# A change to a kernel

A Trainium2 kernel in raw Bass. Each change is traced through the code before it is run; then its result is given, and at the end why.

## The inputs

From the reference program:

~~~python
kernel_name = 'mk_flamingo_gated_d1_seqx_r4_7540d6'
~~~

The reference program's inputs, by name, type and shape:

~~~text
x: float32 [64, 128, 512]
ctx_512: float32 [64, 128, 128]
g_xattn: float32 [1]
g_ffn: float32 [1]
L0_ffn_Wr: float32 [512, 32]
L0_ffn_Wg: float32 [32, 512, 352]
L0_ffn_Wu: float32 [32, 512, 352]
L0_ffn_Wd: float32 [32, 352, 512]
L0_ffn_Wsg: float32 [512, 1408]
L0_ffn_Wsu: float32 [512, 1408]
L0_ffn_Wsd: float32 [1408, 512]
L0_ffn_Wse: float32 [512, 1]
~~~

## The kernel

This version passes the check below. Parts that the changes do not touch are left out, as marked.

~~~python
import concourse.bass as bass
from concourse import mybir
from contextlib import ExitStack
F32 = mybir.dt.float32
F32R = mybir.dt.float32r
U32 = mybir.dt.uint32
I32 = mybir.dt.int32
ALU = mybir.AluOpType
ACT = mybir.ActivationFunctionType
AX = mybir.AxisListType
NB, S, E = 64, 128, 512
NH, NKV, D = 32, 8, 16
G = NH // NKV
KC = E // 128
TOK = NB * S
NE, TOPK, CAP = 32, 4, 64
FE, FS = 352, 1408
FC = FS // 128
EPS = 1e-5
NC = 4
ROW = E + 2 * TOPK
TILE = 512
NT = TOK // TILE
TB = TILE // S
NPAIR = NE // 2
FEC = [(0, 128), (128, 128), (256, FE - 256)]
WCH = FS // (NB // 2)
def wait(eng, sem, value):
    if not isinstance(value, int) or value > 0:
        eng.wait_ge(sem, value)
def alone(eng, sem):
    eng.sem_inc(sem, 1)
class Count:
    def __init__(self, sem):
        self.sem, self.at, self.base, self.turn = sem, 0, 0, 0
    def inc(self, ins, n=1):
        self.at += n
        ins.then_inc(self.sem, n)
    def value(self):
        return self.base + self.at + self.turn
    def wait(self, eng):
        eng.wait_ge(self.sem, self.value())
# ... lines 43 to 50 left out
    def n(self):
        return 2 * self.pair + self.off
# ... lines 53 to 61 left out
def build(nc, x, ctx_in, g_xattn, g_ffn, Wr, Wg, Wu, Wd, Wsg, Wsu, Wsd, Wse, out):
    x_t = x
    out_rows = out.rearrange("b s e -> (b s) e")
    xn_dram = nc.dram_tensor("xn_rows", (TOK + 1, ROW), F32, kind="Internal").ap()
    xT_dram = nc.dram_tensor("xn_cols", (KC, 128, TOK), F32, kind="Internal").ap()
    stack = ExitStack()
    with stack:
        def maker(scope):
            def sb(name, shape, dt=F32):
                return scope.enter_context(nc.sbuf_tensor(name, shape, dt))
            def ps(name, shape, dt=F32):
                return scope.enter_context(nc.psum_tensor(name, shape, dt))
            def sem(name):
                return scope.enter_context(nc.semaphore(name))
            return sb, ps, sem
        sb, _, sem = maker(stack)
        ident = sb("ident", [128, 128])
# ... lines 79 to 86 left out
        WORK = TOK // 4
# ... lines 88 to 92 left out
        with ExitStack() as scope:
# ... lines 94 to 101 left out
            qt = [sb(f"qt{i}", [128, NC, G * 128], F32R) for i in range(2)]
            kt = [sb(f"kt{i}", [128, NC, 2 * 128], F32R) for i in range(2)]
            probs = [sb(f"probs{i}", [128, 2 * 512]) for i in range(4)]
            ot_sb = [sb(f"ot_sb{i}", [128, 512]) for i in range(2)]
            o_sb = sb("o_sb", [128, E])
            rec = sb("rec", [128, 16])
            x2 = [sb(f"x2_{i}", [128, E]) for i in range(2)]
# ... lines 109 to 113 left out
            st1, st2 = sb("st1", [128, 6]), sb("st2", [128, 6])
            mv1 = [sb(f"mv1_{i}", [128, 2]) for i in range(2)]
            mv2 = [sb(f"mv2_{i}", [128, 2]) for i in range(2)]
            ve1, rs1 = sb("ve1", [128, 1]), sb("rs1", [128, 1])
            ve2, rs2 = sb("ve2", [128, 1]), sb("rs2", [128, 1])
            mhalf = sb("mhalf", [128, 1])
            lg = [sb(f"lg{i}", [128, NE + 1]) for i in range(2)]
            v8 = [sb(f"v8_{i}", [128, 8]) for i in range(2)]
            i8 = sb("i8", [128, 8], U32)
            iota_e = sb("iota_e", [128, NE])
            idx_f = [sb(f"idx_f{i}", [128, TOPK]) for i in range(2)]
            is_top = [sb(f"is_top{i}", [128, TOPK, NE]) for i in range(2)]
            two_sum = sb("two_sum", [128, 2, NE])
            one_sum = sb("one_sum", [128, NE])
            gx, gf = sb("gx", [128, 1]), sb("gf", [128, 1])
            key_of = sb("key_of", [128, NB])
# ... lines 130 to 134 left out
            p_pv = ps("p_pv", [128, 512])
            p_ot = ps("p_ot", [128, 512])
# ... lines 137 to 146 left out
            spare_d, spare_p, spare_s = sem("spare_d"), sem("spare_p"), sem("spare_s")
# ... lines 148 to 150 left out
            rs1_done, rs2_done, qraw_done = sem("rs1_done"), sem("rs2_done"), sem("qraw_done")
            top_done, kept = sem("top_done"), sem("kept")
            stat1, stat2 = sem("stat1"), sem("stat2")
            ks_done, qs_done, xn_done = sem("ks_done"), sem("qs_done"), sem("xn_done")
            pool_chain, dve_chain = sem("pool_chain"), sem("dve_chain")
            tq_mm, k_mm, p1_mm, p2_mm = sem("tq_mm"), sem("k_mm"), sem("p1_mm"), sem("p2_mm")
            pv_mm, ot_mm, mt_mm = sem("pv_mm"), sem("ot_mm"), sem("mt_mm")
            xnT_mm, lg_mm = sem("xnT_mm"), sem("lg_mm")
            max_done, exp_done, tq_done = sem("max_done"), sem("exp_done"), sem("tq_done")
            kt_done, pv_done, mt_done = sem("kt_done"), sem("pv_done"), sem("mt_done")
            ot_done, x2_done, xnT_done, lg_done = sem("ot_done"), sem("x2_done"), sem("xnT_done"), sem("lg_done")
            FIRST, LAST = 7, 61
            def iterations(eng, body, count=None):
                for b in range(FIRST):
                    body(Batch((b - 1) // 2, b - 2 * ((b - 1) // 2)))
                start = count.at if count else 0
                with eng.Fori((FIRST - 1) // 2, (LAST - 1) // 2) as pair:
                    if count:
                        count.turn = (pair - (FIRST - 1) // 2) * count.per_turn
                    body(Batch(pair, 1))
                    body(Batch(pair, 2))
                if count:
                    assert count.at - start == count.per_turn, count.at - start
                    count.turn = 0
                    count.at = start + count.per_turn * ((LAST - FIRST) // 2)
                for b in range(LAST, NB + 4):
                    body(Batch((b - 1) // 2, b - 2 * ((b - 1) // 2)))
            def weights_load(B):
                return B.off == 1 and (not isinstance(B.pair, int) or 0 <= B.pair < NB // 2)
            def weights_split(B):
                return B.off == 2 and (not isinstance(B.pair, int) or 0 <= B.pair < NB // 2)
            def w_cols(tensor, pair):
                return tensor[:, :, :, :].rearrange("p w k n -> p (w k) n")[:, :, bass.ts(pair, WCH)]
            block = scope.enter_context(nc.Block())
            @block.sync
            def _(sp):
# ... lines 187 to 196 left out
                def body(B):
                    if isinstance(B.n, int) and B.n == 0:
                        load_in(B)
                        load_in(B + 1)
                        load_in(B + 2)
                    for c in range(NC):
                        b, h = (B - 1, 1) if c == 0 else (B, 0)
                        if c % 2 == 0 and b.ok:
                            wait(sp, mt_done, 2 * b.n + h + 1)
                            sp.dma_start(qt[b.par][0:65:64, 2 * h:2 * h + 2, :].bitcast(F32),
                                         mt[h][:, :].bitcast(F32)).then_inc(mrow_in[h], 16)
                        if c == 0:
                            if (B - 1).ok:
                                wait(sp, x2_done, (B - 1).n - 1)
                                sp.dma_start(xres[(B - 1).par][:, :], x_t[(B - 1).n]).then_inc(xres_in[(B - 1).par], 16)
                            if (B - 3).ok:
                                b = B - 3
                                wait(sp, xn_done, b.n + 1)
                                sp.dma_start(xn_dram[bass.ts(b.n, 128), 0:E], xn[b.par][:, :]).then_inc(xn_out[b.par], 16)
                        if c == 1:
                            if B.ok:
                                wait(sp, pv_mm, 2 * (B.n - 1))
                                if isinstance(B.n, int) and B.n < 2:
                                    sp.wait_ge(pads, 4)
                                sp.dma_start(vals[B.par][:, :, 0:D], ctx_in[B.n].rearrange("t (g d) -> t g d", d=D)).then_inc(v_in[B.par], 16)
                            if (B - 3).ok:
                                b = B - 3
                                wait(sp, xnT_done, b.n + 1)
                                alone(sp, spare_s)
                                sp.dma_start(xT_dram[:, :, bass.ts(b.n, 128)].rearrange("k p t -> p k t"), xnT[b.par][:, :, :]).then_inc(xnT_out[b.par], 16)
                        if c == 2 and (B + 3).ok:
                            load_in(B + 3)
                        if c == 2 and (B - 2).ok:
                            b = B - 2
                            wait(sp, x2_done, b.n + 1)
                            sp.dma_start(out_rows[bass.ts(b.n, 128), :], x2[b.par][:, :]).then_inc(x2_out[b.par], 16)
                    if weights_load(B):
                        wait(sp, wlo_done, B.pair)
                        alone(sp, spare_s)
                        for w, src in enumerate((Wsg, Wsu)):
                            sp.dma_start(wst[:, w, :, :], src.rearrange("(k p) n -> p k n", p=128)[:, :, bass.ts(B.pair, WCH)]).then_inc(wst_in, 16)
                    if isinstance(B.n, int) and B.n == LAST:
                        for i in range(2):
                            sp.wait_ge(xnT_out[i], 32)
                        sp.dma_start(x_first[:, :, :], xT_dram[:, :, 0:TILE].rearrange("k p t -> p k t")).then_inc(x_first_in, 16)
# ... lines 242 to 247 left out
            def _(pool):
# ... lines 249 to 254 left out
                nc.gpsimd.iota(iota_e[:, :], pattern=[[1, NE]], base=0, channel_multiplier=0,
                               allow_small_or_imprecise_dtypes=True).then_inc(id0, 1)
                pool.wait_ge(id0, 3)
                nc.gpsimd.iota(key_of[:, :], pattern=[[-S, NB]], base=TOK, channel_multiplier=-1,
                               allow_small_or_imprecise_dtypes=True).then_inc(id0, 1)
                pool.wait_ge(id0, 4)
                pool.wait_ge(pads, 8)
                chain = Count(pool_chain)
                def inverse_root(b, stat, mv, ve, rs, used, done):
                    pool.wait_ge(stat, b.n + 1)
                    alone(pool, spare_p)
                    chain.inc(nc.gpsimd.tensor_scalar(ve[:, :], mv[b.par][:, 1:2], EPS, None, ALU.add))
                    chain.wait(pool)
                    wait(pool, used, b.n)
                    alone(pool, spare_p)
                    nc.gpsimd.tensor_tensor(rs[:, :], ve[:, :], mhalf[:, :], ALU.pow).then_inc(done, 1)
                def k_stacks(b):
                    pool.wait_ge(kv_in[b.par], 16 * (b.half + 1))
                    wait(pool, k_mm, b.n)
                    alone(pool, spare_p)
                    kin = kv[b.par][:, :].rearrange("p (g d) -> p g d", d=D)
                    nc.gpsimd.tensor_scalar(ks[:, :, 16:32].bitcast(F32R), kin, 1.0, 0.0, ALU.mult, ALU.add)
                    chain.inc(nc.gpsimd.tensor_scalar(ks[:, :, 48:64].bitcast(F32R), kin, 1.0, 0.0, ALU.mult, ALU.add))
                    chain.wait(pool)
                    nc.gpsimd.tensor_tensor(ks[:, :, 32:48], kin, ks[:, :, 16:32], ALU.subtract).then_inc(ks_done, 1)
                def q_stacks(b):
                    pool.wait_ge(qraw_done, b.n + 1)
                    wait(pool, tq_mm, 4 * (b.n - 1))
                    alone(pool, spare_p)
                    def stack(part, g2):
                        return qs[b.par][:, :, :, g2, 16 * part:16 * part + 16]
                    def heads(g2):
                        return qraw[b.par][:, :].rearrange("p (c g i d) -> p c g i d", g=2, i=G, d=D)[:, :, g2, :, :]
                    for part in (1, 2):
                        for g2 in range(2):
                            last = nc.gpsimd.tensor_scalar(stack(part, g2).bitcast(F32R), heads(g2), 1.0, 0.0, ALU.mult, ALU.add)
                    chain.inc(last)
                    chain.wait(pool)
                    for g2 in range(2):
                        last = nc.gpsimd.tensor_tensor(stack(3, g2), heads(g2), stack(1, g2), ALU.subtract)
                    last.then_inc(qs_done, 1)
                def take_top(b):
                    pool.wait_ge(top_done, b.n + 1)
                    alone(pool, spare_p)
                    nc.gpsimd.tensor_copy(top_val[:, bass.ts(b.n, TOPK)], v8[b.par][:, 0:TOPK])
                    nc.gpsimd.tensor_copy(gate_z[:, bass.ts(b.n, 1)], lg[b.par][:, NE:NE + 1])
                    nc.gpsimd.tensor_copy(top_idx[:, bass.ts(b.n, TOPK)], idx_f[b.par][:, :])
                    nc.gpsimd.tensor_tensor(two_sum[:, :, :], is_top[b.par][:, 0:2, :], is_top[b.par][:, 2:4, :], ALU.add).then_inc(kept, 1)
                    pool.wait_ge(kept, b.n + 1)
                    alone(pool, spare_p)
                    chain.inc(nc.gpsimd.tensor_tensor(one_sum[:, :], two_sum[:, 0, :], two_sum[:, 1, :], ALU.add))
                    chain.wait(pool)
                    alone(pool, spare_p)
                    nc.gpsimd.tensor_tensor(chosen[:, bass.ts(b.n, 1), :].rearrange("p a e -> p (a e)"), one_sum[:, :],
                                            key_of[:, bass.ts(b.n, 1)].to_broadcast([128, NE]), ALU.mult)
                def body(B):
                    if isinstance(B.n, int) and B.n == 0:
                        inverse_root(B, stat1, mv1, ve1, rs1, qraw_done, rs1_done)
                        k_stacks(B)
                        q_stacks(B)
                        inverse_root(B + 1, stat1, mv1, ve1, rs1, qraw_done, rs1_done)
                    if (B + 1).ok:
                        k_stacks(B + 1)
                        q_stacks(B + 1)
                    if (B - 5).ok:
                        take_top(B - 5)
                    if (B + 2).ok:
                        inverse_root(B + 2, stat1, mv1, ve1, rs1, qraw_done, rs1_done)
                    if (B - 2).ok:
                        inverse_root(B - 2, stat2, mv2, ve2, rs2, xn_done, rs2_done)
                    if weights_split(B):
                        pool.wait_ge(whi_done, B.pair + 1)
                        alone(pool, spare_p)
                        nc.gpsimd.tensor_tensor(w_cols(wgu_l, B.pair), wst_cols, w_cols(wgu_h, B.pair).bitcast(F32), ALU.subtract).then_inc(wlo_done, 1)
                chain.per_turn = 2 * (1 + 1 + 1 + 1 + 1)
                iterations(pool, body, chain)
                take_top(Batch((NB - 2) // 2, 1))
            @block.scalar
            def _(act):
                act.wait_ge(g_in, 32)
                nc.scalar.activation(tanh_x[:, :], gx[:, :], ACT.Tanh).then_inc(tanh_done, 1)
                nc.scalar.activation(tanh_f[:, :], gf[:, :], ACT.Tanh).then_inc(tanh_done, 1)
                act.wait_ge(pads, 8)
                def k_evac(b):
                    act.wait_ge(k_mm, b.n + 1)
                    wait(act, p2_mm, 4 * (b.n - 1))
                    nc.scalar.activation(kt[b.par][0:64, :, 0:128], p_pv[0:64, :].rearrange("p (c t) -> p c t", c=NC), ACT.Copy)
                    nc.scalar.activation(kt[b.par][64:128, :, 128:256], p_pv[64:128, :].rearrange("p (c t) -> p c t", c=NC),
                                         ACT.Copy).then_inc(kt_done, 1)
                def q_evac(b, c):
                    act.wait_ge(tq_mm, 4 * b.n + c + 1)
                    wait(act, p2_mm, 4 * (b.n - 2) + c + 1)
                    nc.scalar.activation(qt[b.par][:, c, :], p_tq[:, :], ACT.Copy).then_inc(tq_done, 1)
                def pv_evac(b, s):
                    act.wait_ge(pv_mm, 2 * b.n + s + 1)
                    wait(act, ot_mm, 2 * (b.n - 1) + s + 1)
                    nc.scalar.activation(ot_sb[s][:, :], p_pv[:, :], ACT.Copy).then_inc(pv_done, 1)
                def body(B):
                    if isinstance(B.n, int) and B.n == 0:
                        k_evac(B)
                        q_evac(B, 0)
                    for c in range(NC):
                        b = B - 1
                        if b.ok:
                            act.wait_ge(p2_mm, 4 * b.n + c + 1)
                            wait(act, pv_mm, 2 * (b.n - 1) + c // 2 + 1)
                            nc.scalar.activation(probs[c][:, :], p_exp[:, :, :].rearrange("p a b -> p (a b)"), ACT.Exp,
                                                 scale=float(D) ** -0.5).then_inc(exp_done, 1)
                        b, h = (B - 1, 1) if c == 0 else (B, 0)
                        if c % 2 == 0 and b.ok:
                            act.wait_ge(mt_mm, 2 * b.n + h + 1)
                            wait(act, mrow_in[h], 16 * b.n)
                            nc.scalar.activation(mt[h][:, :], p_mt[:, :], ACT.Copy).then_inc(mt_done, 1)
                        if c == 1 and (B - 3).ok:
                            b = B - 3
                            act.wait_ge(xnT_mm, b.n + 1)
                            wait(act, xnT_out[b.par], 16 * b.half)
                            wait(act, lg_mm, b.n - 1)
                            nc.scalar.activation(xnT[b.par][:, :, :].rearrange("p k t -> p (k t)"), p_pv[:, :], ACT.Copy).then_inc(xnT_done, 1)
                        if c == 0 and (B - 2).ok:
                            pv_evac(B - 2, 1)
                        if c == 2 and (B - 1).ok:
                            pv_evac(B - 1, 0)
                        if c == 3 and (B + 1).ok:
                            k_evac(B + 1)
                        if c < 3 and B.ok:
                            q_evac(B, c + 1)
                        if c == 3 and (B + 1).ok:
                            q_evac(B + 1, 0)
                    if weights_split(B):
                        act.wait_ge(wst_in, 32 * (B.pair + 1))
                        nc.scalar.activation(w_cols(wgu_h, B.pair), wst_cols, ACT.Copy).then_inc(whi_done, 1)
                iterations(act, body)
            @block.vector
            def _(dve):
                for i in range(2):
                    nc.vector.memset(vals[i][:, :, 16:32], 0.0).then_inc(pads, 1)
                dve.wait_ge(pads, 2)
                for i in range(2):
# ... lines 394 to 405 left out
                def stats(source, st):
                    chain.inc(nc.vector.bn_stats(st[:, :], source))
                    return chain.value()
                def aggregate(b, st, count, mv, done):
                    dve.wait_ge(dve_chain, count)
                    alone(dve, spare_d)
                    nc.vector.bn_aggr(mv[b.par][:, :], st[:, :]).then_inc(done, 1)
                def stats_x(b):
                    dve.wait_ge(x_in[b.par], 16 * (b.half + 1))
                    return stats(xs[b.par][:, :], st1)
                def layer_norm(b, source, mv, rs, ready, target, done):
                    dve.wait_ge(ready, b.n + 1)
                    nc.vector.tensor_scalar(target[b.par][:, :], source[b.par][:, :], mv[b.par][:, 0:1], rs[:, 0:1],
                                            ALU.subtract, ALU.mult).then_inc(done, 1)
                def norm_x(b):
                    wait(dve, qs_done, b.n - 1)
                    layer_norm(b, xs, mv1, rs1, rs1_done, qraw, qraw_done)
                def p_out():
                    return p_ot[:, :].rearrange("p (i q r) -> p i q r", i=G, q=4)
                def invert_sums(b, s):
                    dve.wait_ge(ot_mm, 2 * b.n + s + 1)
                    chain.inc(nc.vector.reciprocal(rec[:, :].rearrange("p (i q) -> p i q", i=G), p_out()[:, :, :, D]))
                    return chain.value()
                def normalise(b, s, count):
                    dve.wait_ge(dve_chain, count)
                    if s == 0:
                        wait(dve, x2_done, b.n)
                    ov = o_sb[:, 256 * s:256 * s + 256].rearrange("p (q i d) -> p i q d", q=4, i=G)
                    rv = rec[:, :].rearrange("p (i q) -> p i q", i=G).unsqueeze(3).to_broadcast([128, G, 4, D])
                    nc.vector.tensor_tensor(ov, p_out()[:, :, :, 0:D], rv, ALU.mult).then_inc(ot_done, 1)
                def body(B):
                    if isinstance(B.n, int) and B.n == 0:
                        aggregate(B, st1, stats_x(B), mv1, stat1)
                        norm_x(B)
                        aggregate(B + 1, st1, stats_x(B + 1), mv1, stat1)
                    for c in range(NC):
                        if c == 2 and (B - 2).ok:
                            b = B - 2
                            dve.wait_ge(ot_done, 2 * b.n + 2)
                            dve.wait_ge(xres_in[b.par], 16 * (b.half + 1))
                            wait(dve, x2_out[b.par], 16 * b.half)
                            nc.vector.scalar_tensor_tensor(x2[b.par][:, :], o_sb[:, :], tanh_x[:, 0:1], xres[b.par][:, :],
                                                           ALU.mult, ALU.add).then_inc(x2_done, 1)
                        if c == 2 and (B - 4).ok:
                            b = B - 4
                            dve.wait_ge(lg_mm, b.n + 1)
                            wait(dve, kept, b.n - 1)
                            nc.vector.tensor_copy(lg[b.par][:, :], p_ot[:, 0:NE + 1]).then_inc(lg_done, 1)
                        if c == 1:
                            if (B - 2).ok:
                                inverted = invert_sums(B - 2, 1)
                            if (B + 2).ok:
                                aggregate(B + 2, st1, x_stats, mv1, stat1)
                            if (B - 2).ok:
                                normalise(B - 2, 1, inverted)
                        if c == 2 and (B - 2).ok:
                            dve.wait_ge(x2_done, (B - 2).n + 1)
                            x2_stats = stats(x2[B.par][:, :], st2)
                        if B.ok:
                            dve.wait_ge(p1_mm, 4 * B.n + c + 1)
                            if c % 2 == 0:
                                wait(dve, mt_mm, 2 * (B.n - 1) + c // 2 + 1)
                            nc.vector.tensor_reduce(negmax[c // 2][:, :].rearrange("p (g c i) -> p c i g", g=2, c=2)[:, c % 2, :, :],
                                                    p_max[:, :, :].rearrange("p a (h g t) -> p (a h) g t", g=2, t=128),
                                                    AX.X, ALU.max, negate=True).then_inc(max_done, 1)
                        if c == 0:
                            if (B + 1).ok:
                                norm_x(B + 1)
                            if (B + 2).ok:
                                x_stats = stats_x(B + 2)
                        if c == 2 and (B - 4).ok:
                            dve.wait_ge(lg_done, (B - 4).n + 1)
                            alone(dve, spare_d)
                            chain.inc(nc.vector.max(v8[B.par][:, :], lg[B.par][:, 0:NE]))
                            top_count = chain.value()
                        if c == 2 and (B - 2).ok:
                            aggregate(B - 2, st2, x2_stats, mv2, stat2)
                        if c == 2 and (B - 4).ok:
                            dve.wait_ge(dve_chain, top_count)
                            alone(dve, spare_d)
                            chain.inc(nc.vector.max_index(i8[:, :], v8[B.par][:, :], lg[B.par][:, 0:NE]))
                            top_count = chain.value()
                        if c == 3 and (B - 4).ok:
                            dve.wait_ge(dve_chain, top_count)
                            alone(dve, spare_d)
                            chain.inc(nc.vector.tensor_copy(idx_f[B.par][:, :], i8[:, 0:TOPK]))
                            top_count = chain.value()
                        if c == 3 and (B - 1).ok:
                            normalise(B - 1, 0, invert_sums(B - 1, 0))
                        if c == 3 and (B - 2).ok:
                            b = B - 2
                            wait(dve, xnT_mm, b.n - 1)
                            wait(dve, xn_out[b.par], 16 * b.half)
                            layer_norm(b, x2, mv2, rs2, rs2_done, xn, xn_done)
                        if c == 3 and (B - 4).ok:
                            dve.wait_ge(dve_chain, top_count)
                            alone(dve, spare_d)
                            nc.vector.tensor_tensor(is_top[B.par][:, :, :], iota_e[:, :].unsqueeze(1).to_broadcast([128, TOPK, NE]),
                                                    idx_f[B.par][:, :].unsqueeze(2).to_broadcast([128, TOPK, NE]), ALU.is_equal).then_inc(top_done, 1)
                chain.per_turn = 2 * (1 + 1 + 1 + 1 + 1 + 2)
                iterations(dve, body, chain)
            @block.tensor
            def _(pe):
                pe.wait_ge(consts, 1)
                pe.wait_ge(wr_in, 32)
                pe.wait_ge(pads, 8)
                mm, tr = nc.tensor.matmul, nc.tensor.transpose
                def k_cols(b):
                    pe.wait_ge(ks_done, b.n + 1)
                    wait(pe, pv_done, 2 * b.n - 3)
                    for c in range(NC):
                        last = tr(p_pv[:, 128 * c:128 * c + 128], ks[:, 2 * c:2 * c + 2, :].rearrange("p g r -> p (g r)"), ident[:, :])
                    last.then_inc(k_mm, 1)
# ... lines 519 to 524 left out
                def pv(b, s):
                    pe.wait_ge(exp_done, 4 * b.n + 2 * s + 2)
                    if s == 0:
                        pe.wait_ge(v_in[b.par], 16 * (b.half + 1))
                    wait(pe, pv_done, 2 * b.n + s)
                    if s == 1 and (b + 2).ok:
                        pe.wait_ge(kt_done, b.n + 3)
                    if s == 0 and (b - 2).ok:
                        pe.wait_ge(xnT_done, b.n - 1)
                    for q in range(4):
                        g = 4 * s + q
                        last = mm(p_pv[32 * q:32 * q + 32, :], vals[b.par][:, g, :],
                                  probs[2 * s + q // 2][:, 512 * (q % 2):512 * (q % 2) + 512], start=True, stop=True)
                    last.then_inc(pv_mm, 1)
                def o_cols(b, s):
                    pe.wait_ge(pv_done, 2 * b.n + s + 1)
                    wait(pe, ot_done, 2 * b.n + s)
                    if s == 0 and (b - 3).ok:
                        pe.wait_ge(lg_done, b.n - 2)
                    for i in range(G):
                        last = tr(p_ot[:, 128 * i:128 * i + 128], ot_sb[s][:, 128 * i:128 * i + 128], ident[:, :])
                    last.then_inc(ot_mm, 1)
                def body(B):
                    if isinstance(B.n, int) and B.n == 0:
                        k_cols(B)
                        q_cols(B, 0)
                    for c in range(NC):
# ... lines 552 to 560 left out
                        if c == 1 and (B - 3).ok:
                            b = B - 3
                            pe.wait_ge(xn_done, b.n + 1)
                            pe.wait_ge(pv_done, 2 * b.n + (4 if (b + 1).ok else 2))
                            wait(pe, xnT_done, b.n)
                            for k in range(KC):
                                last = tr(p_pv[:, 128 * k:128 * k + 128], xn[b.par][:, 128 * k:128 * k + 128], ident[:, :])
                            last.then_inc(xnT_mm, 1)
                        if c == 3 and (B + 1).ok:
                            k_cols(B + 1)
                        if c == 2 and (B - 1).ok:
                            pv(B - 1, 0)
                        if c == 2 and (B - 4).ok:
                            b = B - 4
                            pe.wait_ge(xnT_done, b.n + 1)
                            pe.wait_ge(ot_done, 2 * b.n + 6 if (b + 2).ok else 2 * NB)
                            wait(pe, lg_done, b.n)
                            for k in range(KC):
                                last = mm(p_ot[:, 0:NE + 1], xnT[b.par][:, k, :], wr[:, k, :], start=(k == 0), stop=(k == KC - 1))
                            last.then_inc(lg_mm, 1)
                        if c == 0 and (B - 2).ok:
                            pv(B - 2, 1)
                        if c == 1 and (B - 2).ok:
                            o_cols(B - 2, 1)
                        if c == 3 and (B - 1).ok:
                            o_cols(B - 1, 0)
                        b, h = (B - 1, 1) if c == 0 else (B, 0)
                        if c % 2 == 0 and b.ok:
                            pe.wait_ge(max_done, 4 * b.n + 2 * h + 2)
                            wait(pe, mt_done, 2 * b.n + h)
                            last = tr(p_mt[:, :], negmax[h][:, :], ident[:, :])
                            last.then_inc(mt_mm, 1)
                        if c < 3 and B.ok:
                            q_cols(B, c + 1)
# ... lines 595 to 605 left out
        with ExitStack() as scope:
# ... lines 607 to 654 left out
            ND = len(down_pieces)
# ... lines 656 to 678 left out
            LOOP = (2, NT - 2)
# ... lines 680 to 1029 left out
def hr(pair, f):
    return pair[f % 2]
_INS = ['x', 'ctx_512', 'g_xattn', 'g_ffn', 'L0_ffn_Wr', 'L0_ffn_Wg', 'L0_ffn_Wu', 'L0_ffn_Wd', 'L0_ffn_Wsg', 'L0_ffn_Wsu',
        'L0_ffn_Wsd', 'L0_ffn_Wse']
_OUTS = [((NB, S, E), 'float32')]
def kernel(**inputs):
# ... lines 1036 to 1041 left out
    for name in _INS:
        a = _np.ascontiguousarray(inputs[name])
        arrays[f"in_{name}_dram"] = a
        args.append(nc.dram_tensor(f"in_{name}_dram", a.shape, _mybir.dt.from_np(a.dtype), kind="ExternalInput").ap())
    for i, (shape, dtype) in enumerate(_OUTS):
        dt = _mybir.dt.from_np(_np.dtype(dtype))
        args.append(nc.dram_tensor(f"out_{i}_dram", shape, dt, kind="ExternalOutput").ap())
# ... lines 1049 to 1053 left out
~~~

## The check

Each version is built for the chip and then run in the instruction-level simulator with its race detector on. The run must end, and the outputs must be finite and agree with the reference within bounds. A version can fail by a data race, a semaphore race, a deadlock, NaN or inf, wrong values, a read of memory that it has not written, or a refusal by the build. The simulator fills memory that was never written with NaN and refuses most reads of bytes that still belong to an earlier tile.

## Change 1, to the kernel above

~~~diff
--- before.py
+++ after.py
@@ -102,7 +102,7 @@
             qt = [sb(f"qt{i}", [128, NC, G * 128], F32R) for i in range(2)]
             kt = [sb(f"kt{i}", [128, NC, 2 * 128], F32R) for i in range(2)]
             probs = [sb(f"probs{i}", [128, 2 * 512]) for i in range(4)]
-            ot_sb = [sb(f"ot_sb{i}", [128, 512]) for i in range(2)]
+            turned = [sb(f"turned{i}", [128, 16, 32]) for i in range(2)]
             o_sb = sb("o_sb", [128, E])
             rec = sb("rec", [128, 16])
             x2 = [sb(f"x2_{i}", [128, E]) for i in range(2)]
@@ -123,6 +123,7 @@
             iota_e = sb("iota_e", [128, NE])
             idx_f = [sb(f"idx_f{i}", [128, TOPK]) for i in range(2)]
             is_top = [sb(f"is_top{i}", [128, TOPK, NE]) for i in range(2)]
+            nm1, nm2 = sb("nm1", [128, 1]), sb("nm2", [128, 1])
             two_sum = sb("two_sum", [128, 2, NE])
             one_sum = sb("one_sum", [128, NE])
             gx, gf = sb("gx", [128, 1]), sb("gf", [128, 1])
@@ -154,7 +155,7 @@
             ks_done, qs_done, xn_done = sem("ks_done"), sem("qs_done"), sem("xn_done")
             pool_chain, dve_chain = sem("pool_chain"), sem("dve_chain")
             tq_mm, k_mm, p1_mm, p2_mm = sem("tq_mm"), sem("k_mm"), sem("p1_mm"), sem("p2_mm")
-            pv_mm, ot_mm, mt_mm = sem("pv_mm"), sem("ot_mm"), sem("mt_mm")
+            pv_mm, mt_mm = sem("pv_mm"), sem("mt_mm")
             xnT_mm, lg_mm = sem("xnT_mm"), sem("lg_mm")
             max_done, exp_done, tq_done = sem("max_done"), sem("exp_done"), sem("tq_done")
             kt_done, pv_done, mt_done = sem("kt_done"), sem("pv_done"), sem("mt_done")
@@ -209,10 +210,6 @@
                             if (B - 1).ok:
                                 wait(sp, x2_done, (B - 1).n - 1)
                                 sp.dma_start(xres[(B - 1).par][:, :], x_t[(B - 1).n]).then_inc(xres_in[(B - 1).par], 16)
-                            if (B - 3).ok:
-                                b = B - 3
-                                wait(sp, xn_done, b.n + 1)
-                                sp.dma_start(xn_dram[bass.ts(b.n, 128), 0:E], xn[b.par][:, :]).then_inc(xn_out[b.par], 16)
                         if c == 1:
                             if B.ok:
                                 wait(sp, pv_mm, 2 * (B.n - 1))
@@ -230,6 +227,10 @@
                             b = B - 2
                             wait(sp, x2_done, b.n + 1)
                             sp.dma_start(out_rows[bass.ts(b.n, 128), :], x2[b.par][:, :]).then_inc(x2_out[b.par], 16)
+                    if (B - 3).ok:
+                        b = B - 3
+                        wait(sp, xn_done, b.n + 1)
+                        sp.dma_start(xn_dram[bass.ts(b.n, 128), 0:E], xn[b.par][:, :]).then_inc(xn_out[b.par], 16)
                     if weights_load(B):
                         wait(sp, wlo_done, B.pair)
                         alone(sp, spare_s)
@@ -260,14 +261,17 @@
                 pool.wait_ge(id0, 4)
                 pool.wait_ge(pads, 8)
                 chain = Count(pool_chain)
-                def inverse_root(b, stat, mv, ve, rs, used, done):
+                def inverse_root(b, stat, mv, ve, rs, nm, used, done):
                     pool.wait_ge(stat, b.n + 1)
                     alone(pool, spare_p)
                     chain.inc(nc.gpsimd.tensor_scalar(ve[:, :], mv[b.par][:, 1:2], EPS, None, ALU.add))
                     chain.wait(pool)
                     wait(pool, used, b.n)
                     alone(pool, spare_p)
-                    nc.gpsimd.tensor_tensor(rs[:, :], ve[:, :], mhalf[:, :], ALU.pow).then_inc(done, 1)
+                    chain.inc(nc.gpsimd.tensor_tensor(rs[:, :], ve[:, :], mhalf[:, :], ALU.pow))
+                    chain.wait(pool)
+                    alone(pool, spare_p)
+                    nc.gpsimd.tensor_scalar(nm[:, :], mv[b.par][:, 0:1], rs[:, 0:1], -1.0, ALU.mult, ALU.mult).then_inc(done, 1)
                 def k_stacks(b):
                     pool.wait_ge(kv_in[b.par], 16 * (b.half + 1))
                     wait(pool, k_mm, b.n)
@@ -309,25 +313,26 @@
                                             key_of[:, bass.ts(b.n, 1)].to_broadcast([128, NE]), ALU.mult)
                 def body(B):
                     if isinstance(B.n, int) and B.n == 0:
-                        inverse_root(B, stat1, mv1, ve1, rs1, qraw_done, rs1_done)
+                        inverse_root(B, stat1, mv1, ve1, rs1, nm1, qraw_done, rs1_done)
                         k_stacks(B)
                         q_stacks(B)
-                        inverse_root(B + 1, stat1, mv1, ve1, rs1, qraw_done, rs1_done)
+                        inverse_root(B + 1, stat1, mv1, ve1, rs1, nm1, qraw_done, rs1_done)
                     if (B + 1).ok:
                         k_stacks(B + 1)
                         q_stacks(B + 1)
-                    if (B - 5).ok:
-                        take_top(B - 5)
+                    if (B - 6).ok:
+                        take_top(B - 6)
                     if (B + 2).ok:
-                        inverse_root(B + 2, stat1, mv1, ve1, rs1, qraw_done, rs1_done)
+                        inverse_root(B + 2, stat1, mv1, ve1, rs1, nm1, qraw_done, rs1_done)
                     if (B - 2).ok:
-                        inverse_root(B - 2, stat2, mv2, ve2, rs2, xn_done, rs2_done)
+                        inverse_root(B - 2, stat2, mv2, ve2, rs2, nm2, xn_done, rs2_done)
                     if weights_split(B):
                         pool.wait_ge(whi_done, B.pair + 1)
                         alone(pool, spare_p)
                         nc.gpsimd.tensor_tensor(w_cols(wgu_l, B.pair), wst_cols, w_cols(wgu_h, B.pair).bitcast(F32), ALU.subtract).then_inc(wlo_done, 1)
-                chain.per_turn = 2 * (1 + 1 + 1 + 1 + 1)
+                chain.per_turn = 2 * (2 + 2 + 1 + 1 + 1)
                 iterations(pool, body, chain)
+                take_top(Batch((NB - 2) // 2, 0))
                 take_top(Batch((NB - 2) // 2, 1))
             @block.scalar
             def _(act):
@@ -345,15 +350,23 @@
                     act.wait_ge(tq_mm, 4 * b.n + c + 1)
                     wait(act, p2_mm, 4 * (b.n - 2) + c + 1)
                     nc.scalar.activation(qt[b.par][:, c, :], p_tq[:, :], ACT.Copy).then_inc(tq_done, 1)
-                def pv_evac(b, s):
-                    act.wait_ge(pv_mm, 2 * b.n + s + 1)
-                    wait(act, ot_mm, 2 * (b.n - 1) + s + 1)
-                    nc.scalar.activation(ot_sb[s][:, :], p_pv[:, :], ACT.Copy).then_inc(pv_done, 1)
+                def norm_x(b):
+                    act.wait_ge(rs1_done, b.n + 1)
+                    wait(act, qs_done, b.n - 1)
+                    nc.scalar.activation(qraw[b.par][:, :], xs[b.par][:, :], ACT.Identity, bias=nm1[:, 0:1], scale=rs1[:, 0:1]).then_inc(qraw_done, 1)
+                def norm_x2(b):
+                    act.wait_ge(rs2_done, b.n + 1)
+                    wait(act, xnT_mm, b.n - 1)
+                    wait(act, xn_out[b.par], 16 * b.half)
+                    nc.scalar.activation(xn[b.par][:, :], x2[b.par][:, :], ACT.Identity, bias=nm2[:, 0:1], scale=rs2[:, 0:1]).then_inc(xn_done, 1)
                 def body(B):
                     if isinstance(B.n, int) and B.n == 0:
+                        norm_x(B)
                         k_evac(B)
                         q_evac(B, 0)
                     for c in range(NC):
+                        if c == 0 and (B + 1).ok:
+                            norm_x(B + 1)
                         b = B - 1
                         if b.ok:
                             act.wait_ge(p2_mm, 4 * b.n + c + 1)
@@ -370,17 +383,20 @@
                             act.wait_ge(xnT_mm, b.n + 1)
                             wait(act, xnT_out[b.par], 16 * b.half)
                             wait(act, lg_mm, b.n - 1)
-                            nc.scalar.activation(xnT[b.par][:, :, :].rearrange("p k t -> p (k t)"), p_pv[:, :], ACT.Copy).then_inc(xnT_done, 1)
-                        if c == 0 and (B - 2).ok:
-                            pv_evac(B - 2, 1)
-                        if c == 2 and (B - 1).ok:
-                            pv_evac(B - 1, 0)
+                            nc.scalar.activation(xnT[b.par][:, :, :].rearrange("p k t -> p (k t)"), p_ot[:, :], ACT.Copy).then_inc(xnT_done, 1)
+                        if c == 0 and (B - 3).ok:
+                            norm_x2(B - 3)
                         if c == 3 and (B + 1).ok:
                             k_evac(B + 1)
                         if c < 3 and B.ok:
                             q_evac(B, c + 1)
                         if c == 3 and (B + 1).ok:
                             q_evac(B + 1, 0)
+                        if c == 3 and (B - 4).ok:
+                            b = B - 4
+                            act.wait_ge(lg_mm, b.n + 1)
+                            wait(act, kept, b.n - 1)
+                            nc.scalar.activation(lg[b.par][:, :], p_ot[:, 0:NE + 1], ACT.Copy).then_inc(lg_done, 1)
                     if weights_split(B):
                         act.wait_ge(wst_in, 32 * (B.pair + 1))
                         nc.scalar.activation(w_cols(wgu_h, B.pair), wst_cols, ACT.Copy).then_inc(whi_done, 1)
@@ -412,55 +428,81 @@
                     nc.vector.bn_aggr(mv[b.par][:, :], st[:, :]).then_inc(done, 1)
                 def stats_x(b):
                     dve.wait_ge(x_in[b.par], 16 * (b.half + 1))
+                    wait(dve, stat1, b.n)
                     return stats(xs[b.par][:, :], st1)
-                def layer_norm(b, source, mv, rs, ready, target, done):
-                    dve.wait_ge(ready, b.n + 1)
-                    nc.vector.tensor_scalar(target[b.par][:, :], source[b.par][:, :], mv[b.par][:, 0:1], rs[:, 0:1],
-                                            ALU.subtract, ALU.mult).then_inc(done, 1)
-                def norm_x(b):
-                    wait(dve, qs_done, b.n - 1)
-                    layer_norm(b, xs, mv1, rs1, rs1_done, qraw, qraw_done)
-                def p_out():
-                    return p_ot[:, :].rearrange("p (i q r) -> p i q r", i=G, q=4)
+                def turn(b, s):
+                    dve.wait_ge(pv_mm, 2 * b.n + s + 1)
+                    wait(dve, ot_done, 2 * (b.n - 1) + s + 1)
+                    nc.vector.transpose(turned[s][:, :, :].rearrange("p n r -> p (n r)"), p_pv[:, :]).then_inc(pv_done, 1)
                 def invert_sums(b, s):
-                    dve.wait_ge(ot_mm, 2 * b.n + s + 1)
-                    chain.inc(nc.vector.reciprocal(rec[:, :].rearrange("p (i q) -> p i q", i=G), p_out()[:, :, :, D]))
+                    dve.wait_ge(pv_done, 2 * b.n + s + 1)
+                    wait(dve, ot_done, 2 * b.n + s)
+                    chain.inc(nc.vector.reciprocal(rec[:, :], turned[s][:, :, D]))
                     return chain.value()
                 def normalise(b, s, count):
                     dve.wait_ge(dve_chain, count)
                     if s == 0:
                         wait(dve, x2_done, b.n)
-                    ov = o_sb[:, 256 * s:256 * s + 256].rearrange("p (q i d) -> p i q d", q=4, i=G)
-                    rv = rec[:, :].rearrange("p (i q) -> p i q", i=G).unsqueeze(3).to_broadcast([128, G, 4, D])
-                    nc.vector.tensor_tensor(ov, p_out()[:, :, :, 0:D], rv, ALU.mult).then_inc(ot_done, 1)
+                    ov = o_sb[:, 256 * s:256 * s + 256].rearrange("p (n d) -> p n d", d=D)
+                    rv = rec[:, :].unsqueeze(2).to_broadcast([128, 16, D])
+                    nc.vector.tensor_tensor(ov, turned[s][:, :, 0:D], rv, ALU.mult).then_inc(ot_done, 1)
+                def top_eight(b):
+                    dve.wait_ge(lg_done, b.n + 1)
+                    wait(dve, kept, b.n - 1)
+                    alone(dve, spare_d)
+                    chain.inc(nc.vector.max(v8[b.par][:, :], lg[b.par][:, 0:NE]))
+                    return chain.value()
+                def top_places(b, count):
+                    dve.wait_ge(dve_chain, count)
+                    alone(dve, spare_d)
+                    chain.inc(nc.vector.max_index(i8[:, :], v8[b.par][:, :], lg[b.par][:, 0:NE]))
+                    return chain.value()
+                def top_numbers(b, count):
+                    dve.wait_ge(dve_chain, count)
+                    wait(dve, kept, b.n - 1)
+                    alone(dve, spare_d)
+                    chain.inc(nc.vector.tensor_copy(idx_f[b.par][:, :], i8[:, 0:TOPK]))
+                    return chain.value()
+                def top_mask(b, count):
+                    dve.wait_ge(dve_chain, count)
+                    alone(dve, spare_d)
+                    nc.vector.tensor_tensor(is_top[b.par][:, :, :], iota_e[:, :].unsqueeze(1).to_broadcast([128, TOPK, NE]),
+                                            idx_f[b.par][:, :].unsqueeze(2).to_broadcast([128, TOPK, NE]), ALU.is_equal).then_inc(top_done, 1)
                 def body(B):
                     if isinstance(B.n, int) and B.n == 0:
                         aggregate(B, st1, stats_x(B), mv1, stat1)
-                        norm_x(B)
                         aggregate(B + 1, st1, stats_x(B + 1), mv1, stat1)
                     for c in range(NC):
+                        if c == 0 and (B - 2).ok:
+                            turn(B - 2, 1)
+                        if c == 1:
+                            if (B - 2).ok:
+                                inverted = invert_sums(B - 2, 1)
+                            if (B + 2).ok:
+                                wait(dve, rs1_done, B.n + 1)
+                                aggregate(B + 2, st1, x_stats, mv1, stat1)
+                            if (B - 5).ok:
+                                top_count = top_places(B - 5, top_count)
+                            if (B - 2).ok:
+                                normalise(B - 2, 1, inverted)
                         if c == 2 and (B - 2).ok:
                             b = B - 2
                             dve.wait_ge(ot_done, 2 * b.n + 2)
                             dve.wait_ge(xres_in[b.par], 16 * (b.half + 1))
                             wait(dve, x2_out[b.par], 16 * b.half)
+                            wait(dve, xn_done, b.n - 1)
                             nc.vector.scalar_tensor_tensor(x2[b.par][:, :], o_sb[:, :], tanh_x[:, 0:1], xres[b.par][:, :],
                                                            ALU.mult, ALU.add).then_inc(x2_done, 1)
-                        if c == 2 and (B - 4).ok:
-                            b = B - 4
-                            dve.wait_ge(lg_mm, b.n + 1)
-                            wait(dve, kept, b.n - 1)
-                            nc.vector.tensor_copy(lg[b.par][:, :], p_ot[:, 0:NE + 1]).then_inc(lg_done, 1)
-                        if c == 1:
-                            if (B - 2).ok:
-                                inverted = invert_sums(B - 2, 1)
-                            if (B + 2).ok:
-                                aggregate(B + 2, st1, x_stats, mv1, stat1)
-                            if (B - 2).ok:
-                                normalise(B - 2, 1, inverted)
+                            dve.wait_ge(x2_done, b.n + 1)
+                            x2_stats = stats(x2[b.par][:, :], st2)
+                        if c == 2 and (B - 1).ok:
+                            turn(B - 1, 0)
+                        if c == 2 and (B - 5).ok:
+                            top_count = top_numbers(B - 5, top_count)
+                        if c == 3 and (B - 5).ok:
+                            top_mask(B - 5, top_count)
                         if c == 2 and (B - 2).ok:
-                            dve.wait_ge(x2_done, (B - 2).n + 1)
-                            x2_stats = stats(x2[B.par][:, :], st2)
+                            aggregate(B - 2, st2, x2_stats, mv2, stat2)
                         if B.ok:
                             dve.wait_ge(p1_mm, 4 * B.n + c + 1)
                             if c % 2 == 0:
@@ -469,41 +511,16 @@
                                                     p_max[:, :, :].rearrange("p a (h g t) -> p (a h) g t", g=2, t=128),
                                                     AX.X, ALU.max, negate=True).then_inc(max_done, 1)
                         if c == 0:
-                            if (B + 1).ok:
-                                norm_x(B + 1)
                             if (B + 2).ok:
                                 x_stats = stats_x(B + 2)
-                        if c == 2 and (B - 4).ok:
-                            dve.wait_ge(lg_done, (B - 4).n + 1)
-                            alone(dve, spare_d)
-                            chain.inc(nc.vector.max(v8[B.par][:, :], lg[B.par][:, 0:NE]))
-                            top_count = chain.value()
-                        if c == 2 and (B - 2).ok:
-                            aggregate(B - 2, st2, x2_stats, mv2, stat2)
-                        if c == 2 and (B - 4).ok:
-                            dve.wait_ge(dve_chain, top_count)
-                            alone(dve, spare_d)
-                            chain.inc(nc.vector.max_index(i8[:, :], v8[B.par][:, :], lg[B.par][:, 0:NE]))
-                            top_count = chain.value()
-                        if c == 3 and (B - 4).ok:
-                            dve.wait_ge(dve_chain, top_count)
-                            alone(dve, spare_d)
-                            chain.inc(nc.vector.tensor_copy(idx_f[B.par][:, :], i8[:, 0:TOPK]))
-                            top_count = chain.value()
+                            if (B - 5).ok:
+                                top_count = top_eight(B - 5)
                         if c == 3 and (B - 1).ok:
                             normalise(B - 1, 0, invert_sums(B - 1, 0))
-                        if c == 3 and (B - 2).ok:
-                            b = B - 2
-                            wait(dve, xnT_mm, b.n - 1)
-                            wait(dve, xn_out[b.par], 16 * b.half)
-                            layer_norm(b, x2, mv2, rs2, rs2_done, xn, xn_done)
-                        if c == 3 and (B - 4).ok:
-                            dve.wait_ge(dve_chain, top_count)
-                            alone(dve, spare_d)
-                            nc.vector.tensor_tensor(is_top[B.par][:, :, :], iota_e[:, :].unsqueeze(1).to_broadcast([128, TOPK, NE]),
-                                                    idx_f[B.par][:, :].unsqueeze(2).to_broadcast([128, TOPK, NE]), ALU.is_equal).then_inc(top_done, 1)
-                chain.per_turn = 2 * (1 + 1 + 1 + 1 + 1 + 2)
+                chain.per_turn = 2 * (1 + 1 + 1 + 1 + 1 + 1 + 1)
                 iterations(dve, body, chain)
+                last_batch = Batch((NB - 2) // 2, 1)
+                top_mask(last_batch, top_numbers(last_batch, top_places(last_batch, top_eight(last_batch))))
             @block.tensor
             def _(pe):
                 pe.wait_ge(consts, 1)
@@ -529,21 +546,12 @@
                     wait(pe, pv_done, 2 * b.n + s)
                     if s == 1 and (b + 2).ok:
                         pe.wait_ge(kt_done, b.n + 3)
-                    if s == 0 and (b - 2).ok:
-                        pe.wait_ge(xnT_done, b.n - 1)
                     for q in range(4):
-                        g = 4 * s + q
-                        last = mm(p_pv[32 * q:32 * q + 32, :], vals[b.par][:, g, :],
-                                  probs[2 * s + q // 2][:, 512 * (q % 2):512 * (q % 2) + 512], start=True, stop=True)
+                        heads = probs[2 * s + q // 2][:, 512 * (q % 2):512 * (q % 2) + 512].rearrange("p (i s) -> p i s", i=G)
+                        for j in range(4):
+                            last = mm(p_pv[32 * j:32 * j + 32, 128 * q:128 * q + 128], vals[b.par][:, 4 * s + q, :],
+                                      heads[:, :, 32 * j:32 * j + 32], start=True, stop=True)
                     last.then_inc(pv_mm, 1)
-                def o_cols(b, s):
-                    pe.wait_ge(pv_done, 2 * b.n + s + 1)
-                    wait(pe, ot_done, 2 * b.n + s)
-                    if s == 0 and (b - 3).ok:
-                        pe.wait_ge(lg_done, b.n - 2)
-                    for i in range(G):
-                        last = tr(p_ot[:, 128 * i:128 * i + 128], ot_sb[s][:, 128 * i:128 * i + 128], ident[:, :])
-                    last.then_inc(ot_mm, 1)
                 def body(B):
                     if isinstance(B.n, int) and B.n == 0:
                         k_cols(B)
@@ -561,29 +569,24 @@
                         if c == 1 and (B - 3).ok:
                             b = B - 3
                             pe.wait_ge(xn_done, b.n + 1)
-                            pe.wait_ge(pv_done, 2 * b.n + (4 if (b + 1).ok else 2))
-                            wait(pe, xnT_done, b.n)
+                            wait(pe, lg_done, b.n - 1)
                             for k in range(KC):
-                                last = tr(p_pv[:, 128 * k:128 * k + 128], xn[b.par][:, 128 * k:128 * k + 128], ident[:, :])
+                                last = tr(p_ot[:, 128 * k:128 * k + 128], xn[b.par][:, 128 * k:128 * k + 128], ident[:, :])
                             last.then_inc(xnT_mm, 1)
                         if c == 3 and (B + 1).ok:
                             k_cols(B + 1)
                         if c == 2 and (B - 1).ok:
                             pv(B - 1, 0)
-                        if c == 2 and (B - 4).ok:
+                        if c == 3 and (B - 4).ok:
                             b = B - 4
-                            pe.wait_ge(xnT_done, b.n + 1)
-                            pe.wait_ge(ot_done, 2 * b.n + 6 if (b + 2).ok else 2 * NB)
-                            wait(pe, lg_done, b.n)
+                            pe.wait_ge(xnT_done, b.n + (2 if (b + 1).ok else 1))
+                            if not (b + 1).ok:
+                                pe.wait_ge(lg_done, b.n)
                             for k in range(KC):
                                 last = mm(p_ot[:, 0:NE + 1], xnT[b.par][:, k, :], wr[:, k, :], start=(k == 0), stop=(k == KC - 1))
                             last.then_inc(lg_mm, 1)
                         if c == 0 and (B - 2).ok:
                             pv(B - 2, 1)
-                        if c == 1 and (B - 2).ok:
-                            o_cols(B - 2, 1)
-                        if c == 3 and (B - 1).ok:
-                            o_cols(B - 1, 0)
                         b, h = (B - 1, 1) if c == 0 else (B, 0)
                         if c % 2 == 0 and b.ok:
                             pe.wait_ge(max_done, 4 * b.n + 2 * h + 2)
~~~

### Trace

1. Hunks in order.
 - `ot_sb` becomes `turned[2]`, [128,16,32]; `nm1`, `nm2` [128,1] are added; `ot_mm` goes.
 - SP: the store of `xn` (`xn_out`) moves to the end of the body.
 - Pool: `inverse_root` gains a product into `nm`, and the power joins `chain`. `take_top` lags by 6, `per_turn` is 14, and an extra tail call is added.
 - ACT: it loses `pv_evac` and gains `norm_x`, `norm_x2` and the `lg` copy. `xnT` is read from `p_ot`.
 - DVE: it gains `turn` and loses the norms and the `lg` copy. The top-k chain is split over c=0..3 at lag 5, and self waits are added.
 - PE: `pv` becomes 16 matmuls, `o_cols` goes, `xnT` uses `p_ot`, and the logits move to c=3.

2. Does the new attention layout give the right elements? The matmul writes `p_pv[32*j:32*j+32, 128*q:128*q+128]` with stationary `vals[:, 4*s+q, :]` and moving `heads[:, :, 32*j:32*j+32]`. Row 32j+r, column 32(4q+i)+t therefore holds dimension r of head (q,i) for token 32j+t. The Trainium skill (VectorE) says the DVE transpose turns 32×32 blocks independently, so `turned[32j+t, 4q+i, r]` results. Column D is the sum, and the output order `(n d)` equals the old `(q i d)`. The layout agrees.

3. Is `p_pv` fully written and undisturbed by sixteen `start=True`? Four j by four q cover 128 partitions by 512 columns. The skill's PSUM page says `first_mm` clears bits and not data, and nothing accumulates here. Output starts 0/32/64/96 are legal column tiles. A VectorE read of fp32 PSUM is allowed. The skill does not separately mention a PSUM source for the DVE transpose, so a small build risk stays.

4. `p_pv` sequence on PE in body B: `pv(B-2,1)`, `pv(B-1,0)`, `k_cols(B+1)`.
 - The first waits `pv_done` ≥ 2B-3, which is `turn(B-2,0)`, and `kt_done` ≥ B+1.
 - The second waits 2B-2, which is `turn(B-2,1)`.
 - `k_cols` waits 2(B+1)-3 = 2B-1, which is `turn(B-1,0)`.
 - At B=10 these are 17, 18 and 19, in the order DVE increments.
 - At B=64, `pv(62,1)` skips `kt_done`, but `pv(61,1)` already waited for 64.

5. `p_ot` now carries only `xnT(B-3)` at c=1 and logits(B-4) at c=3. The transposes wait `lg_done` ≥ B-4, so logits(B-5) have been copied out. The logits wait `xnT_done` ≥ b+2 = B-2, so `xnT(B-3)` has been read. At B=67, b=63: `xnT_done` ≥ 64 and `lg_done` ≥ 63. No bank is left open to two engines.

6. `turned`, `rec`, `o_sb`. `turn(B-2,1)` waits `ot_done` ≥ 2B-4 and `turn(B-1,0)` waits 2B-3; both are the previous `normalise` of that buffer. `invert_sums` waits `pv_done` for its input and `ot_done` ≥ 2b+s for `rec`. For s=0, `normalise` waits `x2_done` ≥ b before touching `o_sb`.

7. Is `rs1`/`nm1` overwritten before ACT reads it? `wait(pool, used, b.n)` precedes the power, and `norm_x` increments `qraw_done` after reading both. `mv1[par]` is now read late, by the `nm` product, but `aggregate(B+2)` waits `rs1_done` ≥ B+1. For `mv2[par]`, the line `wait(dve, xn_done, b.n - 1)` proves `norm_x2(B-4)` done, hence `rs2_done` for it. The same line guards `x2[par]` against ACT's read.

8. `st1` gained `wait(dve, stat1, b.n)`, but `st2` did not. The removed `layer_norm` held `rs2_done`, so can `bn_stats` of B-2 overwrite `st2` under `bn_aggr` of B-3?
 - In the loop, ACT's `norm_x2(B-3)` waits `rs2_done` ≥ B-2 before `q_evac(B,1)`, whose result feeds the c=1 scores. DVE waits `p1_mm` ≥ 4B+2 before c=2.
 - At B=64 that path is gone. There, `bn_aggr` of batch 61 is followed in body 63 by `invert_sums(62,0)` with `chain.inc`, and `normalise` waits on that count.
 - The skill calls the VectorE queue strict FIFO, so the counted later completion covers the earlier read. Closed.

9. Chain counts. Pool per body: 2+2 for the roots, and one each for k, q and top = 7, so 14 a turn. DVE: x stats, x2 stats, two reciprocals, max, max_index, copy = 7, so 14 a turn. Both match the assertion. `top_count` is set at c=0 and used at c=1..3 of the same body.

10. Top-k buffers. `lg[par]` on ACT waits `kept` ≥ b-1, after Pool's copies of b-2. `v8`, `idx_f` and `is_top` have the same bound through `top_eight` and `top_numbers`. `i8` is protected because `top_places` waits a chain count beyond the previous copy. In the tail, bodies reach B=67: the mask covers 62, then DVE handles 63. Pool covers 61 in the body, then 62 (`off` 0) and 63.

11. Could the engines block in a ring?
 - First trip: DVE gives `stat1`=1, Pool gives `rs1_done`=1, ACT's `norm_x(0)` gives `qraw_done`=1. Pool then stacks q(0) and makes root(1), and ACT in body 0 does `norm_x(1)`.
 - Middle trip B: `norm_x(B+1)` needs Pool body B-1, which needs DVE body B-1 c=1. `norm_x2(B-3)` needs DVE body B-1 c=2.
 - ACT's `lg` copy at c=3 needs `kept` ≥ B-5 from Pool body B, whose `take_top(B-6)` needs only the DVE mask of body B-1.
 - `turn(B-1,0)` needs PE c=2, which needs the exp of c=1. PE's `max_done` wait for c=2 asks only for maxima 0 and 1.
 - Last: DVE's 63 waits `lg_done` 64 from ACT body 67, and PE waits `lg_done` 63 from body 66. No ring appears.

12. SP: the moved store waits `xn_done` ≥ B-2 from ACT body B. `norm_x2` waits for the store two batches back, from body B-2. `load_in` and the score matmuls are left out; printed names such as `qraw_done` keep their counts, though ACT now increments some.

13. Values: `nm` = -mean·rs, and Identity gives x·rs + nm. ACT takes [128,1] scale and bias. The Pool operands lie in SBUF. Space is nearly unchanged.

14. Forecast: nothing followed to a failure. The riskiest new access is the DVE transpose of `p_pv` into `turned[s]`, ordered by `pv_mm` before it and by `wait(dve, ot_done, 2 * (b.n - 1) + s + 1)` against reuse. The `st2` rewrite in the tail comes next, closed by the chain wait. A pass is expected.

Verdict before the run: it passes the check (chance of passing: 83 in 100).

### Result

The version passed the check. It also gave the right result on a Trainium2 chip.

## Why change 1 passed

A near version failed with a data race:

~~~text
PsumBankConflict: PSUM bank conflict (core 0): Activation READ(p_ot) and the earlier PE WRITE(p_ot) both use PSUM bank 6, partitions 0-31, and nothing orders them: the earlier instruction is PE instruction #5504 and engine Activation is only synchronized with PE instructions through #5500.
Prior Instruction I-4239 :  PE Matmult out=[dt.float32@p_ot_set:[[512, 128], [1, 33]]] in=[dt.float32@wr_set+99:[[132, 128], [1, 33]], dt.float32@xnT1_set+384:[[512, 128], [1, 128]]] start_tensor_calc=False stop_tensor_calc=True tile_size=(128, 128) tile_position=(0, 0)  update:S[lg_mm]++1
[cut]
~~~

From that version to this one:

~~~diff
--- before.py
+++ after.py
@@ -581,4 +581,6 @@
                             b = B - 4
                             pe.wait_ge(xnT_done, b.n + (2 if (b + 1).ok else 1))
+                            if not (b + 1).ok:
+                                pe.wait_ge(lg_done, b.n)
                             for k in range(KC):
                                 last = mm(p_ot[:, 0:NE + 1], xnT[b.par][:, k, :], wr[:, k, :], start=(k == 0), stop=(k == KC - 1))
~~~

The place most easily broken is the last trip, B=67. In a middle body the logits of b=B-4 are fenced indirectly: `xnT_done` ≥ b+2 needs the transposes of b+1, and those waited `lg_done` ≥ B-4, so ACT had already copied the logits of B-5 out of `p_ot`. For b=63, `(b + 1).ok` is false: no transposes come between, and the wait falls to `xnT_done` ≥ 64, which says nothing of ACT's `lg` copy of 62. The added `pe.wait_ge(lg_done, b.n)`, that is `lg_done` ≥ 63, orders that copy before the new matmuls.

The near version lacks exactly this wait. Its message names a PE write with `stop_tensor_calc=True`, `wr_set+99` and `update:S[lg_mm]++1`, so it is the k=3 matmul. ACT is synchronized only through #5500 and the write is #5504, four later: KC=4, one logits group. The message prints no batch number, but the added wait acts only where `(b + 1).ok` is false, so the pair is the copy of 62 and the logits of 63.

The rule comes from the message, and the Trainium skill's PSUM page agrees: a TensorE write and a ScalarE read must not meet in one bank and quadrant.

The trace in hindsight. Step 5 decided it: it closed the final trip with `xnT_done` ≥ 64 and `lg_done` ≥ 63, of which the near version lacked the second. Step 14 nevertheless called the DVE transpose the riskiest access.

False: step 11's "needs only the DVE mask of body B-1". In Pool body B, `k_stacks(B + 1)` and `q_stacks(B + 1)` come before `take_top(B - 6)`, so `qraw_done` ≥ B+2 is needed too. ACT gives it at c=0, before its `lg` copy at c=3, so no ring follows.

Step 8's loop path and part of step 12 rest on left-out score and load lines. Step 8's tail takes completion order from "strict FIFO", which the page does not spell out for VectorE.

The result settles step 3's doubt: the transpose from PSUM builds, and the chip gave the right result.

To carry over. When a PSUM bank passes between users and one user's wait is implied by another's work in between, check the last trips, where that work is skipped, for a direct wait on the previous read.
